# A change to a kernel

A Trainium2 kernel in Tile. Each change is traced through the code before it is run; then its result is given, and at the end why.

## The reference

~~~python
import numpy as np
import jax
import jax.numpy as jnp
def _softmax(x, axis=-1):
    return jax.nn.softmax(x, axis=axis)
def _gelu(x):
    return jax.nn.gelu(x, approximate=True)
def _silu(x):
    return jax.nn.silu(x)
def _sigmoid(x):
    return jax.nn.sigmoid(x)
def _layernorm(x, axis=-1, eps=1e-5):
    m = jnp.mean(x, axis=axis, keepdims=True)
    v = jnp.var(x, axis=axis, keepdims=True)
    return (x - m) / jnp.sqrt(v + eps)
def _scatter_add(tgt, idx, src, axis=0):
    return tgt.at[idx].add(src)
def _segment_sum(src, seg, n):
    return jax.ops.segment_sum(src, seg, n)
kernel_name = 'mk_adj_preln_d2_adj_512_dbc679'
def setup_inputs(seed: int = 0):
    np.random.seed(seed)
    _w = jnp.asarray
    def _rec_inputs():
        import jax
        import jax.numpy as jnp
        _gk = jax.random.key(seed)
        x = -0.0002928 + 1 * jax.random.normal(jax.random.fold_in(_gk, 1), (4096, 512), jnp.float32)
        _a = jax.random.bernoulli(jax.random.fold_in(_gk, 2), 0.0078125, (4096, 4096))
        _a = jnp.logical_or(_a, jnp.swapaxes(_a, -1, -2))
        _a = jnp.logical_or(_a, jnp.eye(4096, dtype=bool))
        _af = _a.astype(jnp.float32)
        _af = _af * jax.random.uniform(jax.random.fold_in(_gk, 3), (4096, 4096), jnp.float32, 0.05, 5.41998)
        adj = _af
        return x, adj
    x, adj = _rec_inputs()
    def _L0_gnn_setup():
        import jax, jax.numpy as jnp
        import numpy as np
        N = 8192
        D = 512
        key = jax.random.key(seed)
        ks = jax.random.split(key, 6)
        s = 1.0 / np.sqrt(D)
        return {'x': jax.random.normal(ks[0], (N, D), jnp.float32), 'spatial_encoding': jax.random.normal(ks[1], (N, N), jnp.float32), 'edge_encoding': jax.random.normal(ks[2], (N, N), jnp.float32), 'Wq': jax.random.normal(ks[3], (D, D), jnp.float32) * s, 'bq': jnp.zeros((D,), jnp.float32), 'Wk': jax.random.normal(ks[4], (D, D), jnp.float32) * s, 'bk': jnp.zeros((D,), jnp.float32), 'Wv': jax.random.normal(ks[5], (D, D), jnp.float32) * s, 'bv': jnp.zeros((D,), jnp.float32)}
    _L0_gnn_all = _L0_gnn_setup()
    _L0_gnn_in = {k: v for k, v in _L0_gnn_all.items() if k in ('Wq', 'bq', 'Wk', 'bk', 'Wv', 'bv', )}
    del _L0_gnn_all
    def _L1_gnn_setup():
        import jax, jax.numpy as jnp
        import numpy as np
        N, IN_DIM, OUT_DIM, NHEAD = (4096, 512, 64, 8)
        LK_ALPHA = 0.2
        EPS = 1e-06
        NEG_FILL = -32768.0
        key = jax.random.key(seed)
        kx, kw, ka1, ka2, kg = jax.random.split(key, 5)
        x = jax.random.normal(kx, (N, IN_DIM), dtype=jnp.float32)
        lim_w = 1.414 * np.sqrt(6.0 / (IN_DIM + OUT_DIM * NHEAD))
        W = jax.random.uniform(kw, (IN_DIM, OUT_DIM * NHEAD), minval=-lim_w, maxval=lim_w, dtype=jnp.float32)
        lim_a = 1.414 * np.sqrt(6.0 / (OUT_DIM + NHEAD))
        a1 = jax.random.uniform(ka1, (OUT_DIM, NHEAD), minval=-lim_a, maxval=lim_a, dtype=jnp.float32)
        a2 = jax.random.uniform(ka2, (OUT_DIM, NHEAD), minval=-lim_a, maxval=lim_a, dtype=jnp.float32)
        adj = (jax.random.uniform(kg, (N, N)) < 0.05).astype(jnp.float32)
        adj = jnp.maximum(adj, jnp.eye(N, dtype=jnp.float32))
        graph = adj
        mask = adj.astype(bool)
        a_ln = jnp.ones((OUT_DIM,), dtype=jnp.float32)
        b_ln = jnp.zeros((OUT_DIM,), dtype=jnp.float32)
        return {'x': x, 'graph': graph, 'mask': mask, 'W': W, 'a1': a1, 'a2': a2, 'a_ln': a_ln, 'b_ln': b_ln}
    _L1_gnn_all = _L1_gnn_setup()
    _L1_gnn_in = {k: v for k, v in _L1_gnn_all.items() if k in ('W', 'a1', 'a2', 'a_ln', 'b_ln', )}
    del _L1_gnn_all
    return {
        "x": x,
        "adj": adj,
        "L0_gnn_Wq": _L0_gnn_in["Wq"],
        "L0_gnn_bq": _L0_gnn_in["bq"],
        "L0_gnn_Wk": _L0_gnn_in["Wk"],
        "L0_gnn_bk": _L0_gnn_in["bk"],
        "L0_gnn_Wv": _L0_gnn_in["Wv"],
        "L0_gnn_bv": _L0_gnn_in["bv"],
        "L1_gnn_W": _L1_gnn_in["W"],
        "L1_gnn_a1": _L1_gnn_in["a1"],
        "L1_gnn_a2": _L1_gnn_in["a2"],
        "L1_gnn_a_ln": _L1_gnn_in["a_ln"],
        "L1_gnn_b_ln": _L1_gnn_in["b_ln"],
    }
def reference(x, adj, L0_gnn_Wq, L0_gnn_bq, L0_gnn_Wk, L0_gnn_bk, L0_gnn_Wv, L0_gnn_bv, L1_gnn_W, L1_gnn_a1, L1_gnn_a2, L1_gnn_a_ln, L1_gnn_b_ln):
    import jax
    import jax.numpy as jnp
    def _L0_gnn_ref(x, spatial_encoding, edge_encoding, Wq, bq, Wk, bk, Wv, bv):
        import jax, jax.numpy as jnp
        import numpy as np
        N = 8192
        D = 512
        q = x @ Wq.T + bq
        k = x @ Wk.T + bk
        v = x @ Wv.T + bv
        scale = 1.0 / jnp.sqrt(jnp.asarray(q.shape[-1], q.dtype))
        a = q @ k.T * scale + spatial_encoding + edge_encoding
        attn = jax.nn.softmax(a, axis=-1)
        return attn @ v
    def _L1_gnn_ref(x, graph, mask, W, a1, a2, a_ln, b_ln):
        import jax, jax.numpy as jnp
        import numpy as np
        N, IN_DIM, OUT_DIM, NHEAD = (4096, 512, 64, 8)
        LK_ALPHA = 0.2
        EPS = 1e-06
        NEG_FILL = -32768.0
        n = x.shape[0]
        nX = (x @ W).reshape(n, NHEAD, OUT_DIM).transpose(1, 0, 2)
        mean = nX.mean(-1, keepdims=True)
        std = jnp.std(nX, axis=-1, ddof=1, keepdims=True)
        nX = a_ln * (nX - mean) / (std + EPS) + b_ln
        at1 = jnp.einsum('kno,ok->kn', nX, a1)[:, :, None]
        at2 = jnp.einsum('kno,ok->kn', nX, a2)[:, :, None]
        kg = at1 + at2.transpose(0, 2, 1)
        kg = jax.nn.leaky_relu(kg, negative_slope=LK_ALPHA)
        kg = kg * graph[None, :, :]
        mg = jnp.where(mask[None, :, :], kg, NEG_FILL)
        attention = jax.nn.softmax(mg, axis=-1)
        y = attention @ nX + nX
        y = y.transpose(1, 0, 2).reshape(n, NHEAD * OUT_DIM)
        return jax.nn.elu(y)
    h = jnp.maximum(_layernorm(x, axis=-1), 0.0)
    x = x + _L0_gnn_ref(h, adj, adj, L0_gnn_Wq, L0_gnn_bq, L0_gnn_Wk, L0_gnn_bk, L0_gnn_Wv, L0_gnn_bv)
    h = jnp.maximum(_layernorm(x, axis=-1), 0.0)
    x = x + _L1_gnn_ref(h, adj, adj, L1_gnn_W, L1_gnn_a1, L1_gnn_a2, L1_gnn_a_ln, L1_gnn_b_ln)
    return x
~~~

## The kernel

This version passes the check below. Parts that the changes do not touch are left out, as marked.

~~~python
import math
from contextlib import ExitStack
import concourse.bass as bass
import concourse.tile as tile
from concourse import mybir
from concourse.bass import ts
from concourse.masks import make_identity
from concourse._compat import with_exitstack
F32 = mybir.dt.float32
BF16 = mybir.dt.bfloat16
AF = mybir.ActivationFunctionType
ALU = mybir.AluOpType
# ... lines 13 to 15 left out
P = 128
N = 4096
D = 512
NH = 8
HD = 64
NB = N // P
SB = 4
NS = NB // SB
# ... lines 24 to 29 left out
LOWEST = -3.0e38
GC = 512
NI = N // GC
HG = 4
# ... lines 34 to 86 left out
):
    nc = tc.nc
    seq = tc.keep_in_program_order
# ... lines 90 to 94 left out
    const = ctx.enter_context(tc.tile_pool(name="const", bufs=1))
    dram = ctx.enter_context(tc.tile_pool(name="dram", bufs=1, space=DRAM))
    ident = const.tile([P, P], F32, name="ident")
    make_identity(nc, ident)
    ident_b = const.tile([P, P], BF16, name="ident_b")
    nc.vector.tensor_copy(ident_b, ident)
    mhalf = const.tile([P, SB * NH], F32, name="mhalf")
    nc.vector.memset(mhalf, -0.5)
    at2m = const.tile([P, NB, NH], F32, name="at2m")
    HB = HD + 1
    back = const.tile([P, 2, HB], F32, name="back")
# ... lines 106 to 109 left out
    h_d = dram.tile([NS, P, KC, GC], F32, name="h_d")
    s_d = dram.tile([NS, P, 4, KC // 2, 2, P], F32, name="s_d")
    q_d = dram.tile([NI, P, KC, GC], F32, name="q_d")
    t_d = dram.tile([NI, P, 4, KC // 2, GC // 2], F32, name="t_d")
    x1_d = dram.tile([NI, 2, P, 2, SB, P], F32, name="x1_d")
    gT_d = dram.tile([NB, P, N], F32, name="gT_d")
    nT_d = dram.tile([NB, P, N], BF16, name="nT_d")
    z2_d = dram.tile([P, 2, N], BF16, name="z2_d")
    z1_d = dram.tile([P, 2, N], BF16, name="z1_d")
    nX_d = dram.tile([NB, P, D], F32, name="nX_d")
    own_d = dram.tile([NI, 2, P, 2, SB, P], F32, name="own_d")
    u4_d = dram.tile([NB, NH, P], F32, name="u4_d")
    at2_d = dram.tile([NB, P, NH], F32, name="at2_d")
    def store_block(queue, ap, ic, b, rows):
        for g in range(2):
            seq(queue.dma_start(
                out=ap[ic, g, :, :, b, :],
                in_=rows[:, ts(g, 2 * P)].rearrange("p (f d) -> p f d", d=P),
            ))
    def inverse_root(engine, pool, v, n, name):
# ... lines 130 to 134 left out
        seq(engine.tensor_scalar(w, w, -0.5, 1.5, ALU.mult, ALU.add))
        seq(engine.tensor_mul(r, r, w))
        return r
    def means(pool, rows, name):
        st = pool.tile([P, SB, 6], F32, name=f"{name}st", tag=f"{name}st", bufs=2)
        mv = pool.tile([P, SB, 2], F32, name=f"{name}mv", tag=f"{name}mv", bufs=2)
        for b in range(SB):
            seq(nc.vector.bn_stats(st[:, b, :], rows[b]))
# ... lines 143 to 146 left out
    bln2_sb = const.tile([P, HD], F32, name="bln2_sb")
    at_b = const.tile([P, 2, NH], F32, name="at_b")
    coef = const.tile([P, SB, 2, 2, 2], F32, name="coef")
    parts = const.tile([P, SB, 4, HG, 32], BF16, name="parts")
    def over_heads(t):
        return t.unsqueeze(1).to_broadcast([P, NH, HD])
    def over_dims(t):
        return t.unsqueeze(2).to_broadcast([P, NH, HD])
    def attention_vectors(prod):
        for t, a in ((aa[0], a1T), (aa[1], a2T)):
            seq(nc.scalar.dma_start(
                out=t.rearrange("p h e -> p (h e)"), in_=a[None, :].to_broadcast([P, D])
            ))
        for t, a in ((aln_sb, a_ln), (bln2_sb, b_ln)):
            seq(nc.scalar.dma_start(out=t, in_=a[None, :].to_broadcast([P, HD])))
        prod = prod.rearrange("p (h e) -> p h e", e=HD)
        for e in range(2):
            seq(nc.vector.tensor_scalar_mul(aa[e], aa[e], SLOPE))
# ... lines 165 to 173 stand in the diff
        seq(nc.vector.memset(back, 0.0))
        mine = const.tile([P, 2], F32, name="mine")
        lastm = const.tile([P, 1], F32, name="lastm")
        seq(nc.vector.tensor_scalar_mul(lastm, aln_sb[:, HF : HF + 1], -1.0))
        for e in range(2):
            block = ident[:, e * HD : e * HD + HF]
            seq(nc.vector.tensor_mul(back[:, e, 0:HF], block, aln_sb[:, 0:HF]))
            seq(nc.vector.tensor_reduce(mine[:, e : e + 1], block, AX.X, ALU.add))
            seq(nc.vector.tensor_mul(back[:, e, HF : HF + 1], mine[:, e : e + 1], lastm))
            seq(nc.vector.tensor_copy(back[:, e, HD:HB], ident[:, e * HD + HF : (e + 1) * HD]))
    prep = ctx.enter_context(tc.tile_pool(name="prep", bufs=1))
    w1_sb = prep.tile([P, KC, NH, HD], F32, name="w1_sb")
    w1a_sb = prep.tile([P, KC, 2, NH], F32, name="w1a_sb")
    def center_weights():
        m = prep.tile([P, KC, NH], F32, name="w1m")
        seq(nc.vector.tensor_reduce(m, w1_sb, AX.X, ALU.add))
        seq(nc.vector.tensor_scalar_mul(m, m, 1.0 / HD))
        seq(nc.vector.tensor_sub(w1_sb, w1_sb, m.unsqueeze(3).to_broadcast([P, KC, NH, HD])))
    def weigh_weights(k):
        for e in range(2):
            t = prep.tile([P, NH, HD], F32, name="prod", tag="prod", bufs=2)
            seq(nc.gpsimd.tensor_mul(t, w1_sb[:, k], aa[e]))
            seq(nc.vector.tensor_reduce(w1a_sb[:, k, e, :], t, AX.X, ALU.add))
    def make_ready(ic, x1s, small, at_step, gap, last):
# ... lines 198 to 201 left out
        rows = slice(ic * SB, (ic + 1) * SB)
# ... lines 203 to 216 left out
        def norm(b):
            r, shift = state["ln"]
            xn = prep.tile([P, D], F32, name="xn", tag="xn", bufs=1)
            seq(nc.scalar.activation(
                xn, x1s[b], AF.Identity, scale=r[:, b : b + 1], bias=shift[:, b : b + 1]
            ))
            state["xn"] = xn
        def turn():
# ... lines 225 to 229 left out
            seq(nc.scalar.activation(h1, m, AF.Relu))
            state["h1"] = h1
        def project():
            h1 = state.pop("h1")
            m = small([P, 2, GC] if last else [P, GC])
# ... lines 235 to 258 left out
        def variance(b):
            seq(nc.vector.tensor_reduce(var[:, b, :], state.pop("sq"), AX.X, ALU.add))
        def flat(t):
            return t.rearrange("p b h -> p (b h)")
        def root_of(b):
            v = var[:, b, :]
            seq(nc.gpsimd.tensor_scalar(v, v, 1.0 / (HD - 1.0), 1e-30, ALU.mult, ALU.max))
# ... lines 266 to 271 left out
        def root():
            v = flat(var)
            seq(nc.gpsimd.tensor_scalar(v, v, 1.0 / (HD - 1.0), 1e-30, ALU.mult, ALU.max))
# ... lines 275 to 278 left out
        def inverse():
            seq(nc.vector.reciprocal(flat(var), state.pop("r")))
        def scale(b):
# ... lines 282 to 286 left out
        def products(b):
            scale(b)
# ... lines 289 to 291 left out
        def sums_of(b):
            for e in range(2):
                seq(nc.vector.tensor_reduce(at[:, b, e, :], state.pop(e), AX.X, ALU.add))
        def own(b):
            o = prep.tile([P, NH, HD], F32, name="own", tag="prod", bufs=2)
            seq(nc.gpsimd.tensor_mul(o, features(b), over_heads(aln_sb)))
            seq(nc.gpsimd.tensor_add(o, o, over_heads(bln2_sb)))
            store_block(nc.sync, own_d, ic, b, o.rearrange("p h e -> p (h e)"))
        def split():
            seq(nc.gpsimd.tensor_add(
                at, at, at_b.unsqueeze(1).to_broadcast([P, SB, 2, NH])
# ... lines 303 to 305 left out
            nc.sync.dma_start(out=at2_d[rows].rearrange("q p h -> p q h"), in_=at2s)
            for q in range(SB):
                nc.sync.dma_start(
                    out=at2m[q * R : (q + 1) * R, rows, :],
# ... lines 310 to 312 left out
            seq(nc.gpsimd.tensor_mul(
                at2c, at[:, :, 1, :], coef.rearrange("p b g f e -> p b (g f e)")
            ))
            for e, (kind, first) in enumerate(((2, 3), (0, 0))):
                rest = prep.tile([P, SB, NH], F32, name="rest", tag="rest", bufs=2)
                left = at2c if e else at[:, :, 0, :]
                for i in range(3):
                    piece = parts[:, :, kind : kind + 2, :, first + i]
                    seq(nc.gpsimd.tensor_copy(piece, left.rearrange("p b (g h) -> p b g h", h=HG)))
                    if i < 2:
                        seq(nc.gpsimd.tensor_sub(
                            rest.rearrange("p b (g h) -> p b g h", h=HG),
                            left.rearrange("p b (g h) -> p b g h", h=HG), piece,
                        ))
                        left = rest
        def sides(b):
            r = ic * SB + b
            m = small([P, 4, P])
            for kind in range(4):
                seq(nc.tensor.matmul(
                    m[:, kind, :], parts[:, b, kind].rearrange("p h r -> p (h r)"),
                    ident_b, start=True, stop=True,
                ))
            zc = prep.tile([P, 4, P], BF16, name="zc", tag="zc", bufs=2)
            seq(nc.scalar.copy(zc, m))
            for g in range(2):
                nc.sync.dma_start(
                    out=rows_of_sources(z2_d[:, g, ts(ic, GC)])[:, b],
                    in_=zc[:, g, :].rearrange("p (c r) -> p c r", r=R),
                )
            nc.sync.dma_start(out=z1_d[:, :, ts(r, P)], in_=zc[:, 2:4, :])
        def fours():
# ... lines 345 to 349 left out
            seq(nc.scalar.copy(u4c, m))
            nc.sync.dma_start(out=u4_d[rows].rearrange("b h p -> (b h) p"), in_=u4c)
# ... lines 352 to 356 left out
        for b in range(SB):
# ... lines 358 to 364 left out
            if last:
                at_step(d + 4, root_of, b)
                at_step(d + 5, inverse_of, b, late=True)
                at_step(d + 6, scale, b)
# ... lines 369 to 388 left out
    with tc.tile_pool(name="early", bufs=2) as early, tc.tile_pool(name="kv", bufs=1) as kv:
        aa.extend(kv.tile([P, NH, HD], F32, name=f"a{e}_sb") for e in (1, 2))
        v = kv.tile([P, NB, D], F32, name="v")
        TILES = [(ic, jt) for ic in range(NI) for jt in range(NB)]
# ... lines 393 to 403 left out
        def load_adj0(s):
            ic, jt = TILES[s]
# ... lines 406 to 439 left out
        def load_hidden(sb):
            for t, ap in zip(hidden_tiles(sb), (h_d, s_d)):
                flat = "p a b -> p (a b)" if ap is h_d else "p a b c d -> p (a b c d)"
                seq(nc.sync.dma_start(out=t.rearrange(flat), in_=ap[sb].rearrange(flat)))
        with tc.tile_pool(name="proj_c", bufs=1) as pc, tc.tile_pool(
            name="proj", bufs=2
        ) as work, tc.tile_pool(name="proj_ps", bufs=2, space=PSUM) as psum:
# ... lines 447 to 469 left out
            def hidden(sb, xt):
                h, sums = hidden_tiles(sb)
                for k in range(KC):
                    pt = psum.tile([P, 512], F32, name="pt", tag="pt", bufs=2)
# ... lines 474 to 486 left out
                for t, ap in ((h, h_d), (sums, s_d)):
                    flat = "p a b -> p (a b)" if ap is h_d else "p a b c d -> p (a b c d)"
# ... lines 489 to 516 left out
                    prep.tile([P, KC // 2, H], F32, name="ts", tag="x1", bufs=SB) for _ in range(4)
# ... lines 518 to 556 left out
            for k in range(KC):
# ... lines 558 to 563 left out
                seq(nc.scalar.copy(a_sb[:, k, :], pa_ps))
            seq(nc.vector.tensor_reduce(c_sb, wk_rows, AX.X, ALU.add))
# ... lines 566 to 592 left out
        with tc.tile_pool(name="attn", bufs=2) as work, tc.tile_pool(
            name="attn_ps", bufs=2, space=PSUM
        ) as psum:
            ones = work.tile([P, 1], F32, name="ones", tag="ones", bufs=1)
            nc.vector.memset(ones, 1.0)
            later = {}
# ... lines 599 to 601 left out
            def load_residual(ic):
                rows_of[ic] = []
                for b in range(SB):
                    x1 = prep.tile([P, D], F32, name="x1", tag="x1", bufs=SB)
                    nc.sync.dma_start(out=x1, in_=x[ts(ic * SB + b, P), :])
                    rows_of[ic].append(x1)
            def swap(s):
                turned[s] = work.tile([P, GC], F32, name="aT", tag="aT", bufs=6)
                turn_blocks(turned[s], raws.pop(s), TILES[s][1] % SB)
            def for_layer_1(s):
                ic, jt = TILES[s]
                aT = turned[s]
                ng = work.tile([P, GC], BF16, name="ng", tag="ng", bufs=2)
                seq(nc.vector.tensor_scalar(ng, aT, 0.0, NEG_BIG, ALU.is_equal, ALU.mult))
                gs = work.tile([P, GC], F32, name="gs", tag="gs", bufs=2)
                seq(nc.vector.scalar_tensor_tensor(gs, ng, G_MASKED / NEG_BIG, aT, ALU.mult, ALU.add))
                nc.sync.dma_start(out=nT_d[jt, :, ts(ic, GC)], in_=ng)
                nc.sync.dma_start(out=gT_d[jt, :, ts(ic, GC)], in_=gs)
            def product(out, s, name_a, name_b, start):
                ic, jt = TILES[s]
                sides = zip(side_a(jt // SB, jt % SB // 2, name_a), side_b(ic, name_b))
                for k, (a, b) in enumerate(sides):
                    seq(nc.tensor.matmul(
                        out, a, b, start=start and k == 0, stop=k == 1,
                        skip_group_check=not start,
                    ))
            def add_part(s, half, part):
                p = turned[s][:, ts(half, H)]
                seq(nc.vector.tensor_add(p, p, part))
            def exponent0(s):
                ic, jt = TILES[s]
                p = turned.pop(s)
                seq(nc.scalar.activation(p, p, AF.Exp, scale=2.0))
                if jt == 0:
                    totals[ic] = work.tile([P, GC], F32, name="total", tag="total", bufs=2)
# ... lines 637 to 640 left out
            def weighted(s, b):
                ic, jt = TILES[s]
                if jt == 0 and b == 0:
                    sums[ic] = [
                        psum.tile([P, D], F32, name=f"acc{b}", tag=f"acc{b}", bufs=1)
                        for b in range(SB)
                    ]
                seq(nc.tensor.matmul(
                    sums[ic][b], probs[s][:, ts(b, P)], v[:, jt, :], start=jt == 0, stop=jt == NB - 1
# ... lines 650 to 673 left out
            def chunk_end(s, ic):
# ... lines 675 to 684 left out
                def divide(b):
                    seq(nc.vector.scalar_tensor_tensor(
                        x1s[b], accs[b], rinv[:, b : b + 1], x1s[b], ALU.mult, ALU.add
# ... lines 688 to 691 left out
            def rows_done(s, ic, pt4, x1s):
                seq(nc.vector.tensor_tensor(low0, low0, pt4, ALU.min))
                seq(nc.vector.tensor_tensor(high0, high0, pt4, ALU.max))
                if ic + 1 < NI:
                    store_rows(ic, x1s)
                    def at_step(d, f, *a, late=False):
                        later.setdefault(s + 1 + d, []).append(lambda: f(*a))
# ... lines 699 to 712 left out
            for s in range(0, n_tiles, 2):
                ic, jt = TILES[s]
# ... lines 715 to 719 left out
                if jt == 16 and ic + 1 < NI:
# ... lines 721 to 736 left out
                for f in later.pop(s, []):
# ... lines 738 to 750 left out
                for f in later.pop(s + 1, []):
                    f()
                if jt + 2 == NB:
                    rest = chunk_end(s + 1, ic)
                if jt == 28 and ic:
                    load_residual(ic)
            rest()
    nX = []
    with tc.tile_pool(name="ga_in", bufs=2) as inputs, tc.tile_pool(
        name="ga_g", bufs=2
    ) as adjs, tc.tile_pool(name="gat", bufs=1) as gat, tc.tile_pool(
        name="ga", bufs=2
    ) as work, tc.tile_pool(name="ga_ps", bufs=2, space=PSUM) as psum:
        JB = 4
        STEPS = [(ic, hg, jt) for ic in range(NI) for hg in range(NH // HG) for jt in range(NB)]
        n_steps = len(STEPS)
# ... lines 767 to 772 stand in the diff
            seq(nc.sync.dma_start(
                out=z2, in_=z2_d[:, STEPS[q * JB][1], jt * P : (jt + JB) * P]
            ))
            ng = inputs.tile([P, JB, GC], BF16, name="nb", tag="nb", bufs=2)
            seq(nc.sync.dma_start(
                out=ng, in_=nT_d[jt : jt + JB, :, ts(ic, GC)].rearrange("t p i -> p t i")
            ))
            nx = inputs.tile([P, JB, GC], BF16, name="nx", tag="nx", bufs=2)
            for r in range(2):
                seq(nc.sync.dma_start(
                    out=nx[ts(r, HD)],
                    in_=nT_d[jt : jt + JB, ts(1 - r, HD), ts(ic, GC)].rearrange("t p i -> p t i"),
                ))
            g = adjs.tile([P, JB, GC], F32, name="g", tag="g", bufs=2)
            seq(nc.sync.dma_start(
                out=g, in_=gT_d[jt : jt + JB, :, ts(ic, GC)].rearrange("t p i -> p t i")
            ))
            loads[q] = (g, (ng, nx), z2)
        def cols(ic, hg):
            rows = slice(ic * GC, (ic + 1) * GC)
# ... lines 793 to 808 stand in the diff
                ap[r, c.start + f * P : c.start + (f + 1) * P].rearrange("(b p) d -> p b d", p=P)
# ... lines 810 to 841 stand in the diff
            rights[n] = right
        def both_heads(n):
            return loads[n // JB][0][:, STEPS[n][2] % JB, :].unsqueeze(1).to_broadcast([P, 2, GC])
        def right_leaky(n):
            ic, hg, jt = STEPS[n]
            t = work.tile([P, HG, GC], F32, name="t", tag="t", bufs=6)
# ... lines 848 to 854 stand in the diff
        def right_weigh(n):
            t = logits[n]
            seq(nc.gpsimd.tensor_mul(t[:, 2:4, :], t[:, 2:4, :], both_heads(n)))
        def left_weigh(n):
            seq(nc.vector.tensor_mul(logits[n][:, 0:2, :], lefts.pop(n), both_heads(n)))
        def exponent(n, heads=slice(0, HG)):
            t = logits[n][:, heads, :]
            seq(nc.scalar.activation(t, t, AF.Exp))
        def values(n, hf):
            ic, hg, jt = STEPS[n]
            grp = groups[ic, hg]
            if jt == 0 and hf == 0:
                grp["acc"] = [
                    psum.tile([P, GC], F32, name=f"acc{hf}", tag=f"acc{hf}", bufs=1) for hf in range(2)
                ]
            t = logits.pop(n) if hf else logits[n]
# ... lines 871 to 877 stand in the diff
            ob = work.tile([P, 2, GC], F32, name="ob", tag="ob", bufs=1)
            y = work.tile([P, 2, SB * 2, HD], F32, name="y", tag="y", bufs=1)
# ... lines 880 to 887 stand in the diff
                else:
# ... lines 889 to 898 stand in the diff
                rinv = inverses[:, ic, hg, hf, ks[0] : ks[-1] + 1]
                seq(nc.vector.reciprocal(rinv, v[:, :, :, HD]))
                seq(nc.vector.tensor_mul(
                    y[:, hf].rearrange("p (k q) e -> p k q e", k=2)[:, ks[0] : ks[-1] + 1],
                    v[:, :, :, 0:HD],
                    rinv.unsqueeze(3).to_broadcast([P, len(ks), 4, HD]),
                ))
            def add(t, what):
                seq(nc.gpsimd.dma_start(out=flat(t), in_=what, accum_op=ALU.add))
            def of_group(ap):
# ... lines 909 to 929 stand in the diff
                    nc.sync.dma_start(
                        out=ap, in_=e[:, f].rearrange("p (b h) e -> p b (h e)", h=2)
                    )
            if n > n_steps:
                of_rows = [last_in[0][:, 2 * k : 2 * k + 2, :] for k in range(2)]
                def half(t, hf):
                    return t[:, hf].rearrange("p q e -> p (q e)")
                copies()
                to_rows(0)
                divide(0)
                to_rows(1)
                divide(1)
                room()
# ... lines 943 to 955 stand in the diff
                        in_=e[:, hf].rearrange("p (b h) e -> p b (h e)", h=2),
                    )
# ... lines 958 to 976 stand in the diff
            for q in range(SB):
                seq(nc.sync.dma_start(
                    out=nX[k][q * R : (q + 1) * R].rearrange("p c h e -> p c (h e)"),
                    in_=nX_d[k * SB + q].rearrange("(c r) d -> r c d", r=R),
                ))
        def ones_in(k):
            seq(nc.vector.memset(nX[k][:, :, :, HF:HD], 1.0))
        load_features(0)
        left, left_late = {}, {}
        def at_step(d, f, *a, late=False):
            (left_late if late else left).setdefault(1 + d, []).append(lambda: f(*a))
# ... lines 988 to 993 left out
        def extra(n, place):
            for f in later.pop((n, place), []):
                f()
        last_in = []
        for n in range(n_steps + 4):
            q = n // JB + 1
            if n == n_steps:
                last_in.append(work.tile([P, HG, GC], F32, name="t", tag="t", bufs=6))
                for k, ap in enumerate((own_d, x1_d)):
                    seq(nc.sync.dma_start(
                        out=last_in[0][:, 2 * k : 2 * k + 2, :].rearrange("p f c -> p (f c)"),
                        in_=ap[NI - 1, 1].rearrange("p f b d -> p (f b d)"),
                    ))
            if n == 1:
                store_rows(NI - 1, last_rows)
            if n % JB == (2 if q == NS - 1 else 0) and q < n_steps // JB:
                load_adj(q)
                if q < NS:
# ... lines 1012 to 1017 stand in the diff
                f()
            if n + 1 < n_steps:
                left_sums(n + 1)
            if n % JB == 2 and n // JB < NS:
                ones_in(n // JB)
# ... lines 1023 to 1035 stand in the diff
                    loads.pop((n - 4) // JB)
            if done and STEPS[n - 4][2] == NB - 1:
                if ready:
                    exponent(n - 2, slice(0, 2))
                finish(n, *STEPS[n - 4][:2])
                if ready:
                    exponent(n - 2, slice(2, 4))
            elif ready:
                exponent(n - 2)
            for f in left_late.pop(n, []):
                f()
# ... lines 1047 to 1085 left out
):
    nc = tc.nc
    const = ctx.enter_context(tc.tile_pool(name="const", bufs=1))
    dram = ctx.enter_context(tc.tile_pool(name="dram", bufs=1, space=DRAM))
    ident = const.tile([P, P], F32, name="ident")
    make_identity(nc, ident)
    q_d = dram.tile([NB, P, KC, P], F32, name="q_d")
    x1_d = dram.tile([N, D], F32, name="x1_d")
    def relu_layernorm_T(src, sb, work, psum):
# ... lines 1095 to 1106 left out
        for c in range(SB):
            nc.vector.tensor_scalar(
                xt[:, c, :], xt[:, c, :], mv[:, c, 0:1], rstd[:, c : c + 1], ALU.subtract, ALU.mult
            )
        hT = work.tile([P, KC, SB * P], F32, name="hT", tag="hT", bufs=2)
        for k in range(KC):
            pt = psum.tile([P, 512], F32, name="pt", tag="pt", bufs=2)
            for c in range(SB):
                nc.tensor.transpose(pt[:, ts(c, P)], xt[:, c, ts(k, P)], ident)
            nc.scalar.activation(hT[:, k, :], pt, AF.Relu)
        return hT
    with tc.tile_pool(name="kv", bufs=1) as kv:
        kT = kv.tile([P, KC, N], F32, name="kT")
        v = kv.tile([P, NB, D], F32, name="v")
        with tc.tile_pool(name="proj_c", bufs=1) as pc, tc.tile_pool(
            name="proj", bufs=2
        ) as work, tc.tile_pool(name="proj_ps", bufs=2, space=PSUM) as psum:
# ... lines 1124 to 1132 left out
            nc.scalar.dma_start(out=bv_sb, in_=bv[None, :].to_broadcast([P, D]))
            half_scale = 0.5 / math.sqrt(D)
            for sb in range(NS):
                hT = relu_layernorm_T(x, sb, work, psum)
                qs = work.tile([P, KC, SB * P], F32, name="qs", tag="qs", bufs=2)
                for o in range(KC):
# ... lines 1139 to 1143 left out
                    nc.vector.tensor_scalar(
                        qs[:, o, :], pq, bq_sb[:, o : o + 1], half_scale, ALU.add, ALU.mult
# ... lines 1146 to 1148 left out
                for o in range(KC):
# ... lines 1150 to 1154 left out
                    nc.scalar.activation(
                        kT[:, o, ts(sb, 512)], pk, AF.Identity, bias=bk_sb[:, o : o + 1]
# ... lines 1157 to 1164 left out
        with tc.tile_pool(name="attn", bufs=2) as work, tc.tile_pool(
            name="attn_ps", bufs=2, space=PSUM
        ) as psum:
# ... lines 1168 to 1175 left out
            def scores(s, qt):
                m8 = work.tile([P, NC], F32, name="m8", tag="m8", bufs=2)
                for c in range(NC):
# ... lines 1179 to 1183 left out
                    nc.vector.tensor_tensor_reduce(
                        out=s[:, ts(c, 512)], in0=ps, in1=s[:, ts(c, 512)], scale=2.0, scalar=LOWEST,
                        op0=ALU.add, op1=ALU.max, accum_out=m8[:, c : c + 1],
# ... lines 1187 to 1190 left out
            def weighted_values(i, s, xi, total):
                rinv = work.tile([P, 1], F32, name="rinv", tag="rinv", bufs=2)
                nc.vector.reciprocal(rinv, total)
                acc = psum.tile([P, D], F32, name="acc", tag="acc", bufs=2)
                def av(g, pT):
                    for t in range(4):
                        j = 4 * g + t
                        nc.tensor.matmul(
                            acc, pT[:, ts(t, P)], v[:, j, :], start=j == 0, stop=j == NB - 1
                        )
                last = None
                for g in range(NC):
                    pt = psum.tile([P, 512], F32, name="pt", tag="pt", bufs=3)
                    for t in range(4):
                        nc.tensor.transpose(pt[:, ts(t, P)], s[:, ts(4 * g + t, P)], ident)
                    pT = work.tile([P, 512], F32, name="pT", tag="pT", bufs=3)
                    if g % 2:
                        nc.scalar.copy(pT, pt)
                    else:
                        nc.vector.tensor_copy(pT, pt)
# ... lines 1211 to 1215 left out
                nc.vector.scalar_tensor_tensor(o, acc, rinv, xi, ALU.mult, ALU.add)
                nc.sync.dma_start(out=x1_d[ts(i, P), :], in_=o)
            tiles = {0: load(0), 1: load(1)}
            negm = scores(*tiles[0][:2])
            for i in range(NB):
                s, _, xi = tiles.pop(i)
                total = work.tile([P, 1], F32, name="total", tag="total", bufs=2)
                nc.scalar.activation(s, s, AF.Exp, bias=negm, accum_out=total)
                if i + 1 < NB:
                    negm = scores(*tiles[i + 1][:2])
                if i + 2 < NB:
                    tiles[i + 2] = load(i + 2)
                weighted_values(i, s, xi, total)
    gat = ctx.enter_context(tc.tile_pool(name="gat", bufs=1))
    nX = gat.tile([P, NB, D], F32, name="nX")
    at1 = gat.tile([P, NB, NH], F32, name="at1")
    at1s = gat.tile([P, NB, NH], F32, name="at1s")
    rows = gat.tile([3 * NH, N], BF16, name="rows")
    sel = gat.tile([3 * NH, NH, P], BF16, name="sel")
    with tc.tile_pool(name="gat_c", bufs=1) as pc, tc.tile_pool(name="gat_w", bufs=2) as work, tc.tile_pool(
        name="gat_ps", bufs=2, space=PSUM
    ) as psum:
# ... lines 1238 to 1243 left out
        for t, a in ((a1_sb, a1T), (a2_sb, a2T), (aln_sb, a_ln), (bln_sb, b_ln)):
            nc.scalar.dma_start(out=t, in_=a[None, :].to_broadcast(list(t.shape)))
        ident_b = pc.tile([P, P], BF16, name="ident_b")
# ... lines 1247 to 1297 left out
    with tc.tile_pool(name="ga", bufs=2) as work, tc.tile_pool(name="ga_ps", bufs=2, space=PSUM) as psum:
        ITEMS = [(i, h) for i in range(NB) for h in range(NH)]
# ... lines 1300 to 1322 left out
        def weigh(n):
            i, _ = ITEMS[n]
# ... lines 1325 to 1350 left out
        for n, (i, h) in enumerate(ITEMS):
            if h == 0:
                blocks[i]["y"] = work.tile([P, D], F32, name="y", tag="y", bufs=2)
                blocks[i]["acc"] = psum.tile([P, D], F32, name="acc1", tag="acc1", bufs=2)
# ... lines 1355 to 1363 left out
            acc = blocks[i]["acc"][:, ts(h, HD)]
# ... lines 1365 to 1371 left out
            for g in range(NC):
                pt = psum.tile([P, 512], F32, name="pt1", tag="pt1", bufs=2)
# ... lines 1374 to 1390 left out
_SHAPE = (N, D)
def kernel(**inputs):
# ... lines 1393 to 1413 left out
    for name, v in laid.items():
        v = np.ascontiguousarray(v)
        arrays[f"in_{name}_dram"] = v
        args.append(
            nc.dram_tensor(f"in_{name}_dram", v.shape, mybir.dt.from_np(v.dtype), kind="ExternalInput").ap()
        )
    args.append(nc.dram_tensor("out_dram", _SHAPE, F32, kind="ExternalOutput").ap())
# ... lines 1421 to 1424 left out
~~~

## The check

Each version is built for the chip and then run in the instruction-level simulator with its race detector on. The run must end, and the outputs must be finite and agree with the reference within bounds. A version can fail by a data race, a semaphore race, a deadlock, NaN or inf, wrong values, a read of memory that it has not written, or a refusal by the build. The simulator fills memory that was never written with NaN and refuses most reads of bytes that still belong to an earlier tile. Tile gives a tile its slot at its first write; tiles of one tag take their slots in the order in which the code first writes them, while other ready work may be reordered; a deadlock over slots is found when the kernel is built.

## Change 1, to the kernel above

~~~diff
--- before.py
+++ after.py
@@ -165,9 +165,9 @@
             seq(nc.vector.tensor_mul(prod, aa[e], over_heads(bln2_sb)))
             seq(nc.vector.tensor_reduce(at_b[:, e, :], prod, AX.X, ALU.add))
             seq(nc.vector.tensor_mul(aa[e], aa[e], over_heads(aln_sb)))
-        seq(nc.vector.tensor_scalar_mul(bln2_sb, bln2_sb, 2.0))
-        seq(nc.vector.memset(coef[:, :, :, 0, :], 1.0))
-        seq(nc.vector.memset(coef[:, :, :, 1, :], 5.0))
+        seq(nc.vector.tensor_scalar(bln2_sb, bln2_sb, 2.0, -1.0, ALU.mult, ALU.add))
+        seq(nc.vector.memset(coef[:, :, :, :, 0], 1.0))
+        seq(nc.vector.memset(coef[:, :, :, :, 1], 5.0))
         seq(nc.vector.memset(parts, 0.0))
         seq(nc.vector.memset(parts[:, :, 0:2, :, 3:6], 1.0))
         seq(nc.vector.memset(parts[:, :, 2:4, :, 0:3], 1.0))
@@ -767,6 +767,9 @@
         inverses = gat.tile([P, NI, 2, 2, 2, 4], F32, name="inverses")
         loads, logits, groups = {}, {}, {}
         later = {}
+        z1_lefts = [gat.tile([P, GC], BF16, name=f"z1_left{k}") for k in range(2)]
+        for z in z1_lefts:
+            seq(nc.vector.memset(z, 0.0))
         def load_adj(q):
             ic, _, jt = STEPS[q * JB]
             z2 = inputs.tile([P, JB * P], BF16, name="z2", tag="z2", bufs=2)
@@ -793,16 +796,22 @@
             return rows, slice(hg * HG * HD, (hg + 1) * HG * HD)
         def open_group(n, queue):
             ic, hg, _ = STEPS[n]
+            z1_left = z1_lefts[(2 * ic + hg) % 2]
+            for first in (0, HD):
+                rows = slice(first, first + 6)
+                seq(queue.dma_start(out=z1_left[rows, :], in_=z1_d[rows, hg, ts(ic, GC)]))
             z1 = inputs.tile([P, GC], BF16, name="z1", tag="z1", bufs=2)
             seq(queue.dma_start(out=z1, in_=z1_d[:, hg, ts(ic, GC)]))
             u4 = inputs.tile([P, 2, GC], F32, name="u4", tag="u4", bufs=2)
-            for e in range(2):
-                seq(queue.dma_start(
-                    out=u4[:, e, :].rearrange("p (b i) -> p b i", i=P),
-                    in_=u4_d[ic * SB : (ic + 1) * SB, hg * HG + 2 + e, :]
-                    .unsqueeze(0).to_broadcast([P, SB, P]),
-                ))
-            groups[ic, hg] = {"z1": z1, "u4": u4}
+            groups[ic, hg] = {"z1": z1, "z1_left": z1_left, "u4": u4}
+            load_u4(n, 0, queue)
+        def load_u4(n, e, queue):
+            ic, hg, _ = STEPS[n]
+            seq(queue.dma_start(
+                out=groups[ic, hg]["u4"][:, e, :].rearrange("p (b i) -> p b i", i=P),
+                in_=u4_d[ic * SB : (ic + 1) * SB, hg * HG + 1 + 2 * e, :]
+                .unsqueeze(0).to_broadcast([P, SB, P]),
+            ))
         def pair_rows(ap, ic, hg):
             r, c = cols(ic, hg)
             return [
@@ -810,32 +819,36 @@
                 for f in range(2)
             ]
         lefts, rights = {}, {}
-        def z_product(n, hh, out, start, stop=False):
+        def z_product(n, hh, out, start):
             ic, hg, jt = STEPS[n]
             rows = slice(32 * hh, 32 * hh + 6)
             seq(nc.tensor.matmul(
                 out, loads[n // JB][2][rows, ts(jt % JB, P)], groups[ic, hg]["z1"][rows, :],
-                start=start, stop=stop, skip_group_check=not start,
+                start=bool(start), stop=False, skip_group_check=not start,
             ))
         def left_sums(n):
             lefts[n] = psum.tile([P, 2, GC], F32, name="l", tag="l", bufs=2)
-            for hh in range(2):
-                z_product(n, hh, lefts[n][:, hh, :], True, True)
+            ic, hg, jt = STEPS[n]
+            for r, c in ((0, 0), (1, 1), (0, 1), (1, 0)):
+                seq(nc.tensor.matmul(
+                    lefts[n][ts(c, HD), r, :], loads[n // JB][2][ts(r, HD), jt % JB * P + c * HD :][:, :HD],
+                    groups[ic, hg]["z1_left"][ts(r, HD), :], start=True, stop=True,
+                ))
         def left_relu(n):
             seq(nc.scalar.activation(lefts[n], lefts[n], AF.Relu, scale=4.0))
         def sums(n):
             jt = STEPS[n][2]
             left = lefts[n]
             right = [psum.tile([P, GC], F32, name=f"r{e}", tag=f"r{e}", bufs=1) for e in range(2)]
-            out = [left[:, 0, :], left[:, 1, :], right[0], right[1]]
-            for hh in (2, 3, 0, 1):
-                z_product(n, hh, out[hh], hh > 1)
+            out = [left[:, 0, :], right[0], left[:, 1, :], right[1]]
+            for hh in (1, 3, 0, 2):
+                z_product(n, hh, out[hh], hh % 2)
             masks = loads[n // JB][1]
-            for first in (2, 0):
+            for first in (1, 0):
                 for r, c in ((0, 0), (1, 1), (0, 1), (1, 0)):
                     rows = ts(r, HD)
                     seq(nc.tensor.matmul(
-                        out[first + r][ts(c, HD), :], ident_b[rows, rows],
+                        out[first + 2 * r][ts(c, HD), :], ident_b[rows, rows],
                         masks[r != c][rows, jt % JB, :], start=False, stop=True,
                         skip_group_check=first == 0,
                     ))
@@ -848,7 +861,7 @@
             logits[n] = t
             right, u4 = rights.pop(n), groups[ic, hg]["u4"]
             for e in (1, 0):
-                h = hg * HG + 2 + e
+                h = hg * HG + 1 + 2 * e
                 seq(nc.vector.scalar_tensor_tensor(
                     t[:, 2 + e, :], u4[:, e, :], at2m[:, jt, h : h + 1], right[e], ALU.max, ALU.add
                 ))
@@ -871,7 +884,7 @@
             for e in range(2):
                 seq(nc.tensor.matmul(
                     grp["acc"][hf][ts(e, HD), :], nX[jt // SB][:, jt % SB, hg * HG + 2 * hf + e, :],
-                    t[:, 2 * hf + e, :], start=jt == 0, stop=jt == NB - 1,
+                    t[:, hf + 2 * e, :], start=jt == 0, stop=jt == NB - 1,
                 ))
         def finish(n, ic, hg):
             grp = groups.pop((ic, hg))
@@ -880,8 +893,8 @@
             def room():
                 grp["e"] = work.tile([P, 2, SB * 2, HD], F32, name="e", tag="ob", bufs=1)
             def copies():
-                for hf in range(2):
-                    seq(nc.scalar.copy(ob[:, hf, :], grp["acc"][hf]))
+                seq(nc.scalar.copy(ob[:, 0, :], grp["acc"][0]))
+                seq(nc.vector.tensor_copy(ob[:, 1, :], grp["acc"][1]))
             def to_rows(hf, ks=range(2)):
                 if len(ks) == 2:
                     pt = psum.tile([P, 2, GC], F32, name="pt1", tag="l", bufs=2)
@@ -889,10 +902,12 @@
                     pt = psum.tile([P, 1, GC], F32, name="pt1", tag="r1", bufs=1)
                 for b in range(2 * ks[0], 2 * ks[-1] + 2):
                     col = (b % 2) * 2 * HB
-                    seq(nc.tensor.matmul(
-                        pt[:, b // 2 - ks[0], col : col + 2 * HB], ob[:, hf, ts(b, P)],
-                        back.rearrange("p e c -> p (e c)"), start=True, stop=True,
-                    ))
+                    for c in range(2):
+                        seq(nc.tensor.matmul(
+                            pt[ts(c, HD), b // 2 - ks[0], col : col + 2 * HB],
+                            ob[:, hf, b * P + c * HD : b * P + (c + 1) * HD],
+                            back.rearrange("p e c -> p (e c)"), start=True, stop=True,
+                        ))
                 grp["pt"] = pt[:, :, 0 : 4 * HB].rearrange("p k (q c) -> p k q c", c=HB)
             def divide(hf, ks=range(2)):
                 v = grp.pop("pt")
@@ -909,21 +924,12 @@
                 return ap[ic, hg].rearrange("p f b d -> p (f b d)")
             def flat(t):
                 return t.rearrange("p f q e -> p (f q e)")
-            def minus(hf):
-                seq(nc.scalar.activation(grp["e"][:, hf], y[:, hf], AF.Relu, scale=-1.0))
-            def exps(hf):
-                e = grp["e"][:, hf]
-                seq(nc.scalar.activation(e, e, AF.Exp, scale=-1.0))
             def negative():
-                seq(nc.gpsimd.tensor_scalar(flat(grp["e"]), flat(y), 0.0, LOWEST, ALU.min, ALU.max))
+                seq(nc.gpsimd.tensor_scalar(flat(grp["e"]), flat(y), -1.0, LOWEST, ALU.min, ALU.max))
             def positive():
-                seq(nc.gpsimd.tensor_scalar(flat(y), flat(y), -LOWEST, 0.0, ALU.min, ALU.max))
-            def exp_of(hf):
-                e = grp["e"][:, hf]
-                seq(nc.scalar.activation(e, e, AF.Exp))
-            def join(hf):
-                e, z = (t[:, hf].rearrange("p q e -> p (q e)") for t in (grp["e"], y))
-                seq(nc.vector.scalar_tensor_tensor(e, e, -1.0, z, ALU.add, ALU.add))
+                seq(nc.gpsimd.tensor_scalar(flat(y), flat(y), -LOWEST, -1.0, ALU.min, ALU.max))
+            def exp_of(e):
+                seq(nc.scalar.activation(e, e, AF.Exp, bias=1.0))
             def close():
                 e = grp["e"]
                 for f, ap in enumerate(pair_rows(out, ic, hg)):
@@ -943,13 +949,11 @@
                 e = grp["e"]
                 for hf in range(2):
                     seq(nc.vector.tensor_add(half(y, hf), half(y, hf), of_rows[0][:, hf]))
-                    minus(hf)
-                    exps(hf)
-                    seq(nc.vector.tensor_scalar_max(half(y, hf), half(y, hf), 0.0))
+                    seq(nc.vector.tensor_scalar_min(half(e, hf), half(y, hf), -1.0))
+                    exp_of(half(e, hf))
+                    seq(nc.vector.tensor_scalar_max(half(y, hf), half(y, hf), -1.0))
                 for hf, queue in enumerate((nc.sync, nc.scalar)):
-                    seq(nc.vector.scalar_tensor_tensor(
-                        half(e, hf), half(e, hf), -1.0, half(y, hf), ALU.add, ALU.add
-                    ))
+                    seq(nc.vector.tensor_add(half(e, hf), half(e, hf), half(y, hf)))
                     seq(nc.vector.tensor_add(half(e, hf), half(e, hf), of_rows[1][:, hf]))
                     queue.dma_start(
                         out=pair_rows(out, ic, hg)[hf],
@@ -958,19 +962,18 @@
                 return
             for hf in range(2):
                 for k in range(2):
-                    d = 1 + 2 * hf + k
-                    later.setdefault((n + d, "mid"), []).append(
+                    later.setdefault((n + 1 + 2 * hf + k, "mid"), []).append(
                         lambda hf=hf, k=k: (to_rows(hf, range(k, k + 1)), divide(hf, range(k, k + 1)))
                     )
             for d, f in (
                 (5, lambda: add(y, of_group(own_d))), (8, room), (8, negative), (9, positive),
-                (10, lambda: exp_of(0)), (12, lambda: exp_of(1)),
-                (11, lambda: join(0)), (13, lambda: join(1)),
-                (14, lambda: add(grp["e"], of_group(x1_d))), (17, close),
+                (10, lambda: exp_of(flat(grp["e"]))), (12, lambda: add(grp["e"], flat(y))),
+                (15, lambda: add(grp["e"], of_group(x1_d))), (21, close),
             ):
                 later.setdefault((n + d, "end"), []).append(f)
             copies()
         open_group(0, nc.sync)
+        load_u4(0, 1, nc.sync)
         load_adj(0)
         def load_features(k):
             nX.append(gat.tile([P, SB, NH, HD], F32, name=f"nX{k}"))
@@ -1012,6 +1015,8 @@
                     load_features(q)
             if n + 10 < n_steps and STEPS[n + 10][2] == 0:
                 open_group(n + 10, nc.sync)
+            if n + 6 < n_steps and STEPS[n + 6][2] == 0:
+                load_u4(n + 6, 1, nc.sync)
             if n < n_steps:
                 sums(n)
             for f in left.pop(n, []):
@@ -1023,13 +1028,14 @@
             if n < n_steps:
                 right_leaky(n)
                 right_weigh(n)
-                left_weigh(n)
             if n + 1 < n_steps:
                 left_relu(n + 1)
             done, ready = 0 <= n - 4 < n_steps, 0 <= n - 2 < n_steps
             if done:
                 values(n - 4, 0)
             extra(n, "mid")
+            if n < n_steps:
+                left_weigh(n)
             if done:
                 values(n - 4, 1)
                 if n % JB == 3:
~~~

### Trace

1. Hunks in order.
   - Setup: `bln2_sb` becomes 2b-1; `coef` is 5.0 on its last index e instead of index f.
   - Two new `z1_left` tiles in `gat` (`[P, GC]` BF16, 1 KiB each), zeroed on VectorE.
   - `open_group` fills 6 rows at 0 and at 64; `u4` loads are split into `load_u4`, on heads 1 and 3.
   - `left_sums` becomes four 64x64 matmuls; `sums` and the mask matmuls are re-indexed.
   - `right_leaky` and `values` use the new head-to-slot mapping.
   - `copies` moves half to VectorE; `to_rows` splits each block by output partitions.
   - The ELU is rewritten around y-1, with `bias=1.0` and an added accumulating DMA.
   - `load_u4(n + 6, 1, ...)` is added; `left_weigh` moves after `extra(n, "mid")`.

2. Does 2b-1 leak into `at_b`? The product `prod = aa[e] * bln2_sb` stands in the loop before the rewrite, on the same engine, and Tile tracks the tile. The later printed reader is `own`. Stored own rows therefore equal the old value minus 1, and y after `add(y, own)` is Y-1.

3. Head mapping. `coef` flattens as (g f e), so the 5 falls on heads 1, 3, 5, 7. In `sums`, `out = [left0, right0, left1, right1]`: heads 0 and 2 are left, 1 and 3 right. `right_leaky` uses h = hg*4+1+2e for `t[:, 2+e]`, and `load_u4` uses the same index. `values` takes head 2*hf+e from slot hf+2*e: hf=0 gives slots 0 and 2 (heads 0, 1), hf=1 gives slots 1 and 3 (heads 2, 3). All agree. `u4_d` and `at2_d` have an NH axis; the stores `u4_d[rows].rearrange("b h p -> (b h) p")` and `at2_d[rows]` cover every head, though the lines computing their values are left out.

4. `z1_left`: who writes each byte? The memset writes all 128 rows, then DMAs write 0:6 (head 0) and 64:70 (head 2, since 32*2=64). Both are Tile-tracked, so the DMAs follow the memset. For r=0, z2 rows 0..63 include head 1's rows 32..37, but `z1_left` is zero there; z2 padding comes from `memset(parts, 0.0)`, so zero times finite. The sum is head 0 alone. Buffer reuse: group 2 opens at n=54 and rewrites index 0, last read by `left_sums(31)` at n=30. Closed by that distance and the tracked dependency.

5. PSUM legality of `left_sums`. The out tile `[P, 2, GC]` covers two banks. Row tile r writes only bank r, at partitions 64c..64c+63. The Trainium skill's PSUM page warns of different row tiles in one bank: here each bank sees one row tile and two column tiles, which is allowed. Each `start=True` clears two quadrants of one bank, and the other half uses the other two quadrants, so no bits are lost. The last slice is 3*128+64=448 to 512, inside z2.

6. Accumulation after the Relu. ScalarE rewrites left with Relu(4s); `z_product` for hh=0 and 2 has hh%2=0, so `start=False`, and bits set by `left_sums` make it add. Rights hh=1 and 3 start. Masks: first=1 gives out[1], out[3]; first=0 gives out[0], out[2]. With r selecting rows, head 1 (row 32) meets mask rows 0..63 and head 3 (row 96) meets rows 64..127, in overlapping rows. The mask source for r != c is `nx[rows r]`, holding nT rows of the other half, so output half c receives its own rows. Correct.

7. `load_u4` timing. Group 1 starts at step 32: opened at n=22, second half at n=26, when `groups[0,1]` exists. Group 0 is loaded before the loop. First use of either is n=32, after both. The two halves are disjoint and `inputs` keeps two slots.

8. Does moving `left_weigh` create a slot cycle in tag "l" (2 slots)? At step n, lefts n and n+1 are live. Mid extras take tag "r1", since `len(ks)` is 1. `left_sums(n+2)` is written in step n+1, after `left_weigh(n)`. Could preparation tiles from `small` take an "l" slot, making `left_sums(n+1)` wait for `left_weigh(n)`, which now sits behind `divide`, which waits for a later PE `to_rows`? That needs a mid extra in the same step. The first `finish` is at n=35, so mids begin at n=36. The last chunk's z2 must be stored before `load_adj(7)` at n=26 (`q == NS - 1`), so its projection precedes that. No coincidence appears in the printed code; the allocation line of `small` is left out.

9. "r1" within a mid step: `right_leaky(n)` reads r1, `to_rows` writes it, `divide` reads it, and `sums(n+1)` follows. The move adds no backward wait there.

10. `copies`: ScalarE reads acc0 and VectorE acc1, separate banks (512 fp32 each), into disjoint halves of `ob`. Each finishes before the next group's `values` first writes that accumulator, through the one-slot tags. PSUM to SBUF is legal for VectorE.

11. `to_rows`: lhsT is 64 columns of `ob`, out partitions 64c.., free 130 columns at 0 or 130, total 260 of 512. K is 128 in both, so different column tiles only. Each matmul is a complete group; clearing bits keeps earlier data. Row 64c+j receives column b*128+64c+j, as before.

12. ELU. With y'=Y-1: max(y',-1)=max(Y,0)-1, and exp(min(y',-1)+1)=exp(min(Y,0)). The sum is elu(Y). LOWEST plus 1 gives exp 0, finite. `bias=1.0` is an immediate in the skill's ScalarE account; how the builder supplies it is not printed.

13. Timing of the tail: own add at 5, e from y at 8, y clamped at 9, exp at 10, e+=y at 12, e+=x1 at 15, close at 21. The two accumulating DMAs hit the same bytes, and the skill's DMA page says the earlier semaphore must be awaited; both are tracked accesses of e, so Tile emits that wait. Accumulate is issued from GpSimd, as required. The next `ob`, sharing e's slot, is at +32, past 21. The penultimate group finishes at n_steps-29, and +21 is within the loop. The final branch computes the same formula, with e first written after `to_rows(1)` has read `ob`.

14. Space: growth is 2 KiB per partition; the total cannot be formed, because many `prep` and `const` tiles are left out. PSUM stays at acc 2 + l 4 + r 2 = 8 banks.

15. Forecast: no fault follows from the printed lines. The riskiest new access is the left accumulate onto quadrant-split banks, closed by one row tile per bank and per-half `start=True`. Residual doubt lies in SBUF room, the constant bias and slot order; a pass is expected.

Verdict before the run: it passes the check (chance of passing: 82 in 100).

### Result

The version passed the check. It also gave the right result on a Trainium2 chip.

## Why change 1 passed

A near version produced NaN or inf:

~~~text
NonfiniteError: dt.float32@t_10408_set:[[2048, 128], [1, 2048]]_acted has 7 nonfinite elements, 0.0026702880859375%
~~~

From that version to this one:

~~~diff
--- before.py
+++ after.py
@@ -167,6 +167,6 @@
             seq(nc.vector.tensor_mul(aa[e], aa[e], over_heads(aln_sb)))
         seq(nc.vector.tensor_scalar(bln2_sb, bln2_sb, 2.0, -1.0, ALU.mult, ALU.add))
-        seq(nc.vector.memset(coef[:, :, :, 0, :], 1.0))
-        seq(nc.vector.memset(coef[:, :, :, 1, :], 5.0))
+        seq(nc.vector.memset(coef[:, :, :, :, 0], 1.0))
+        seq(nc.vector.memset(coef[:, :, :, :, 1], 5.0))
         seq(nc.vector.memset(parts, 0.0))
         seq(nc.vector.memset(parts[:, :, 0:2, :, 3:6], 1.0))
~~~

The riskiest place was which heads get the factor 5.0. `sums` now builds `out = [left[:, 0, :], right[0], left[:, 1, :], right[1]]`, so heads 1 and 3 of each four take the right path, and `right_leaky` uses `h = hg * HG + 1 + 2 * e`.

Its form `max(u4, at2m) + right` is a leaky ReLU only if `right` carries a source term multiplied by 5. The left path adds Relu(4s) to s and needs 1. `coef` flattens as "(g f e)", so `memset(coef[:, :, :, :, 1], 5.0)` gives 5 to heads 1, 3, 5 and 7.

The near version sets 5 on index f: heads 2, 3, 6 and 7. Heads 1 and 5 lack the factor, and left heads 2 and 6 carry it wrongly. Those logits are no longer the leaky ReLU; they are weighed by the adjacency, and `AF.Exp` takes them without a subtracted maximum. The message's 128 by 2048 shape fits `t`, HG * GC = 4 * 512 = 2048, and 7 of 262144 elements is 0.00267%. Likely a few exponents overflowed; the message names no instruction. The rule comes from the code: the factor's heads must be the right path's heads.

The trace in hindsight. Step 3 decided it: it flattened `coef` and matched heads 1, 3, 5 and 7 with `sums`, `right_leaky`, `load_u4` and `values`. It did not say what the 5 does, or that a mismatch could overflow Exp. Step 8 left open how `small` allocates, step 12 how `bias=1.0` is supplied, and step 14 the SBUF total; these rested on left-out lines or unprinted builder behaviour. The pass settles that the kernel builds, fits and ends, and the chip run settles the result there as well.

To carry over. When a change reassigns heads between two formulas, flatten every per-head coefficient by its rearrange string and check that each factor lands on the heads whose formula needs it, above all where an Exp follows with no maximum subtracted.
